# Pacing of the feed-forward weight-magnitude steps on the Vector engine during the first batch's V phase

A Trainium2 kernel in raw Bass, reviewed for correctness before it was run.

## The reference

~~~python
import numpy as np
import jax
import jax.numpy as jnp
def _softmax(x, axis=-1):
    return jax.nn.softmax(x, axis=axis)
def _gelu(x):
    return jax.nn.gelu(x, approximate=True)
def _silu(x):
    return jax.nn.silu(x)
def _sigmoid(x):
    return jax.nn.sigmoid(x)
def _layernorm(x, axis=-1, eps=1e-05):
    m = jnp.mean(x, axis=axis, keepdims=True)
    v = jnp.var(x, axis=axis, keepdims=True)
    return (x - m) / jnp.sqrt(v + eps)
def _scatter_add(tgt, idx, src, axis=0):
    return tgt.at[idx].add(src)
def _segment_sum(src, seg, n):
    return jax.ops.segment_sum(src, seg, n)
kernel_name = 'mk_flamingo_gated_d1_seqx_r4_ab5aec'
def setup_inputs(seed: int=0):
    np.random.seed(seed)
    _w = jnp.asarray
    def _rec_inputs():
        import jax
        import jax.numpy as jnp
        _rk = jax.random.key(seed)
        x = -0.0003929 + 0.9999 * jax.random.normal(jax.random.fold_in(_rk, 1), (4, 512, 512), jnp.float32)
        _lenS = 512 - jax.random.randint(jax.random.fold_in(_rk, 7), (4,), 0, max(1, 512 // 4) + 1, jnp.int32)
        _lenS2 = 1024 - jax.random.randint(jax.random.fold_in(_rk, 8), (4,), 0, max(1, 1024 // 4) + 1, jnp.int32)
        _ctx_2048P = jax.random.normal(jax.random.fold_in(_rk, 11), (4, 16, 512), jnp.float32)
        _ctx_2048c = jax.random.dirichlet(jax.random.fold_in(_rk, 511), 0.3 * jnp.ones((16,), jnp.float32), (4, 1024))
        _ctx_2048t = jnp.einsum('bsk,bkd->bsd', _ctx_2048c, _ctx_2048P)
        _ctx_2048t = _ctx_2048t * jax.lax.rsqrt(jnp.mean(jnp.square(_ctx_2048t)) + 1e-12) * 0.953939
        ctx_2048 = -0.000514642 + 1.00011 * (_ctx_2048t + 0.3 * jax.random.normal(jax.random.fold_in(_rk, 611), (4, 1024, 512), jnp.float32))
        _g = jax.random.normal(jax.random.fold_in(_rk, 9001), (2, 1), jnp.float32)
        _g = jnp.sign(_g) * jnp.maximum(jnp.abs(_g), 1.0) + (_g == 0) * 1.0
        g_xattn = _g[0]
        g_ffn = _g[1]
        return (x, ctx_2048, g_xattn, g_ffn)
    x, ctx_2048, g_xattn, g_ffn = _rec_inputs()
    def _L0_xattn_setup():
        import jax, jax.numpy as jnp
        import numpy as np
        NUM_HEADS = 16
        def _qdq(x):
            s = jnp.maximum(jnp.max(jnp.abs(x), axis=-1, keepdims=True) / 127.0, 1e-08)
            return jnp.clip(jnp.round(x / s), -127.0, 127.0) * s
        key = jax.random.key(seed)
        ks = jax.random.split(key, 8)
        B, N, M, D = (2, 1024, 128, 512)
        w_std = 0.02
        return {'x': jax.random.normal(ks[0], (B, N, D), jnp.float32), 'cond': jax.random.normal(ks[1], (B, M, D), jnp.float32), 'wq': jax.random.normal(ks[2], (D, D), jnp.float32) * w_std, 'bq': jax.random.normal(ks[3], (D,), jnp.float32) * w_std, 'wkv': jax.random.normal(ks[4], (2 * D, D), jnp.float32) * w_std, 'bkv': jax.random.normal(ks[5], (2 * D,), jnp.float32) * w_std, 'wp': jax.random.normal(ks[6], (D, D), jnp.float32) * w_std, 'bp': jax.random.normal(ks[7], (D,), jnp.float32) * w_std}
    _L0_xattn_all = _L0_xattn_setup()
    _L0_xattn_in = {k: v for k, v in _L0_xattn_all.items() if k in ('wq', 'bq', 'wkv', 'bkv', 'wp', 'bp')}
    del _L0_xattn_all
    def _L0_ffn_setup():
        import jax, jax.numpy as jnp
        import numpy as np
        B, S, H, I = (1, 64, 512, 1536)
        def _quantized_matmul(x, w, scale):
            wq = w.astype(jnp.float8_e4m3fn).astype(x.dtype)
            y = jnp.einsum('bsi,io->bso', x, wq)
            return y * scale
        key = jax.random.key(seed)
        ks = jax.random.split(key, 7)
        return {'x': jax.random.normal(ks[0], (B, S, H), dtype=jnp.float32), 'gate_w': jax.random.normal(ks[1], (H, I), dtype=jnp.float32) * 0.02, 'up_w': jax.random.normal(ks[2], (H, I), dtype=jnp.float32) * 0.02, 'down_w': jax.random.normal(ks[3], (I, H), dtype=jnp.float32) * 0.02, 'gate_scale': jax.random.uniform(ks[4], (I,), dtype=jnp.float32, minval=0.5, maxval=1.5), 'up_scale': jax.random.uniform(ks[5], (I,), dtype=jnp.float32, minval=0.5, maxval=1.5), 'down_scale': jax.random.uniform(ks[6], (H,), dtype=jnp.float32, minval=0.5, maxval=1.5)}
    _L0_ffn_all = _L0_ffn_setup()
    _L0_ffn_in = {k: v for k, v in _L0_ffn_all.items() if k in ('gate_w', 'up_w', 'down_w', 'gate_scale', 'up_scale', 'down_scale')}
    del _L0_ffn_all
    return {'x': x, 'ctx_2048': ctx_2048, 'g_xattn': g_xattn, 'g_ffn': g_ffn, 'L0_xattn_wq': _L0_xattn_in['wq'], 'L0_xattn_bq': _L0_xattn_in['bq'], 'L0_xattn_wkv': _L0_xattn_in['wkv'], 'L0_xattn_bkv': _L0_xattn_in['bkv'], 'L0_xattn_wp': _L0_xattn_in['wp'], 'L0_xattn_bp': _L0_xattn_in['bp'], 'L0_ffn_gate_w': _L0_ffn_in['gate_w'], 'L0_ffn_up_w': _L0_ffn_in['up_w'], 'L0_ffn_down_w': _L0_ffn_in['down_w'], 'L0_ffn_gate_scale': _L0_ffn_in['gate_scale'], 'L0_ffn_up_scale': _L0_ffn_in['up_scale'], 'L0_ffn_down_scale': _L0_ffn_in['down_scale']}
def reference(x, ctx_2048, g_xattn, g_ffn, L0_xattn_wq, L0_xattn_bq, L0_xattn_wkv, L0_xattn_bkv, L0_xattn_wp, L0_xattn_bp, L0_ffn_gate_w, L0_ffn_up_w, L0_ffn_down_w, L0_ffn_gate_scale, L0_ffn_up_scale, L0_ffn_down_scale):
    import jax
    import jax.numpy as jnp
    def _L0_xattn_ref(x, cond, wq, bq, wkv, bkv, wp, bp):
        import jax, jax.numpy as jnp
        import numpy as np
        NUM_HEADS = 16
        def _qdq(x):
            s = jnp.maximum(jnp.max(jnp.abs(x), axis=-1, keepdims=True) / 127.0, 1e-08)
            return jnp.clip(jnp.round(x / s), -127.0, 127.0) * s
        B, N, C = x.shape
        M = cond.shape[1]
        H = NUM_HEADS
        Dh = C // H
        q = _qdq(x) @ _qdq(wq).T + bq
        kv = cond @ wkv.T + bkv
        k, v = jnp.split(kv, 2, axis=-1)
        q = q.reshape(B, N, H, Dh)
        k = k.reshape(B, M, H, Dh)
        v = v.reshape(B, M, H, Dh)
        scale = 1.0 / np.sqrt(Dh)
        attn = jax.nn.softmax(jnp.einsum('bnhd,bmhd->bhnm', q, k) * scale, axis=-1)
        o = jnp.einsum('bhnm,bmhd->bnhd', attn, v).reshape(B, N, C)
        out = _qdq(o) @ _qdq(wp).T + bp
        return out
    def _L0_ffn_ref(x, gate_w, up_w, down_w, gate_scale, up_scale, down_scale):
        import jax, jax.numpy as jnp
        import numpy as np
        B, S, H, I = (1, 64, 512, 1536)
        def _quantized_matmul(x, w, scale):
            wq = w.astype(jnp.float8_e4m3fn).astype(x.dtype)
            y = jnp.einsum('bsi,io->bso', x, wq)
            return y * scale
        gate = jax.nn.silu(_quantized_matmul(x, gate_w, gate_scale))
        up = _quantized_matmul(x, up_w, up_scale)
        fuse = gate * up
        return _quantized_matmul(fuse, down_w, down_scale)
    x = x + jnp.tanh(g_xattn[0]) * _L0_xattn_ref(_layernorm(x, axis=-1), ctx_2048, L0_xattn_wq, L0_xattn_bq, L0_xattn_wkv, L0_xattn_bkv, L0_xattn_wp, L0_xattn_bp)
    x = x + jnp.tanh(g_ffn[0]) * _L0_ffn_ref(_layernorm(x, axis=-1), L0_ffn_gate_w, L0_ffn_up_w, L0_ffn_down_w, L0_ffn_gate_scale, L0_ffn_up_scale, L0_ffn_down_scale)
    return x
_drawn_inputs = setup_inputs
def setup_inputs(seed=0):
    import zlib
    import numpy as np
    out = dict(_drawn_inputs(seed))
    spreads = {}
    factors = {'L0_xattn_wq': 8.0, 'L0_xattn_bq': 173.902, 'L0_xattn_bkv': 7.759, 'L0_xattn_bp': 3.729}
    for name, (base, spread) in spreads.items():
        noise = np.random.default_rng([zlib.crc32(name.encode()), seed]).standard_normal(out[name].shape)
        drawn = base * np.exp(spread * noise) if base else spread * noise
        out[name] = jnp.asarray(drawn.astype(out[name].dtype))
    for name, factor in factors.items():
        out[name] = (out[name] * factor).astype(out[name].dtype)
    return out
~~~

## The kernel before

This version passed the check below.

Parts that the change does not touch are left out, as marked.

~~~python
from contextlib import ExitStack
import numpy as np
import concourse.bass as bass
from concourse import mybir
ALU = mybir.AluOpType
ACT = mybir.ActivationFunctionType
AX = mybir.AxisListType
F32 = mybir.dt.float32
F16 = mybir.dt.float16
BF16 = mybir.dt.bfloat16
U16 = mybir.dt.uint16
P = 128
B, N, C = 4, 512, 512
M = 1024
H, DH = 16, 32
F = 1536
HG = P // DH
G = H // HG
CT, NT, MT, FT = C // P, N // P, M // P, F // P
SCALE = 1.0 / float(np.sqrt(DH))
EPS = 1e-5
ROUND = 1.5 * 2.0 ** 23
CMAX = 60000.0
A_RING = (5, 6, 7, 0, 1, 2)
A_SEQ = ["SX"] + [f"XT{c}" for c in range(CT)] + [f"Q{c}" for c in range(CT)] + [f"K{n}" for n in range(8)]
A_SEQ0 = A_SEQ[9:] + A_SEQ[:9] + [f"V{m}" for m in range(MT)]
HI_SEQ = [n for n in A_SEQ if n[0] in "QK"]
HI_SEQ0 = [n for n in A_SEQ0 if n[0] in "QK"]
D_SEQ_LAST = (["DEN"] + [f"O{t}" for t in range(NT)] + [f"OQT{c}" for c in range(CT)]
              + [f"PROJ{t}" for t in range(NT)] + [f"X2T{c}" for c in range(CT)]
              + [f"GU{i}" for i in range(2 * FT)] + [f"DOWN{t}" for t in range(NT)])
D_SEQ = (["V0"] + D_SEQ_LAST[0:5] + ["V1", "V2", "V3"] + D_SEQ_LAST[5:9] + ["V4"] + D_SEQ_LAST[9:13]
         + ["V5", "V6", "V7"] + D_SEQ_LAST[13:])
PIECES0 = {"V5": 4, "V6": 6, "V7": 6}
PIECES = {"K5": 4, "K6": 4, "K7": 5}
S_RING = (0, 1, 2)
M_RING = (3, 4)
M_GROUP = HG * NT * 2 + 1
M_USES = G * M_GROUP
O_BANKS, DEN_BANK = (5, 6), 7
UNITS = G * MT
MAX_PLAN = (6, 6, 5, 5, 5, 5, 0, 0)
SHIFT_UNIT = 6
P_SLOTS = 8
SLOTS = (0, 1, 2, 0)
CTX_CHUNK = 256
CHUNKS = M // CTX_CHUNK
WCH = 512
W_STEPS = 3 * (C * F // P // WCH)
W_EARLY = W_STEPS // 3
STACK_DMAS = 6 * HG
DVE_WQ = 26
DVE_SETUP = 55
DVE_STEPS = 48
# ... lines 55 to 64 left out
D_FREES = sum(map(by_dve, D_SEQ))
# ... lines 66 to 94 left out
def build(nc, ctxT, x, wq, wkvT, wp, gate_w, up_w, down_w, bqT, bkT, bv, bp, gsT, usT, ds,
          g_x, g_f, out):
    with ExitStack() as ctx:
        def sb(name, shape, dt=F32):
            return ctx.enter_context(nc.sbuf_tensor(name, shape, dt))
        def sem(name):
            return ctx.enter_context(nc.semaphore(name))
        ps = ctx.enter_context(nc.psum_tensor("ps", [P, 8, 512], F32))
# ... lines 103 to 389 left out
                    act.wait_ge(oy_ready, b * NT + t + 1)
                    nc.scalar.activation(oq[:, t, :], onrm[:, t, :], ACT.Copy, bias=-ROUND).then_inc(oq_ready, 1)
                for c in range(CT):
                    act.wait_ge(d_full, d_full_count(b, last, f"OQT{c}"))
                    nc.scalar.copy(xqT[:, c, :], bank(d_bank(last, f"OQT{c}"), dt=BF16)[:, 0:N]).then_inc(oqt_copied, 1)
                for c in range(CT):
                    act.wait_ge(d_full, d_full_count(b, last, f"X2T{c}"))
                    nc.scalar.copy(x2T[:, 0, c, :], bank(d_bank(last, f"X2T{c}"))).then_inc(x2_hi, 1)
                def f_split(i):
                    act.wait_ge(fu_ready, b * FT + i + 1)
                    nc.scalar.copy(f2[:, 0, i, :], fus[:, i % 2, :]).then_inc(f_hi, 1)
                for i in range(FT):
                    name = f"GU{2 * i}"
                    act.wait_ge(d_full, d_full_count(b, last, name))
                    if i >= 2:
                        act.wait_ge(fu_ready, b * FT + i - 1)
                    nc.scalar.activation(tmp[:, i % 2, :], bank(d_bank(last, name)), ACT.Silu,
                                         scale=gs_c[:, i:i + 1]).then_inc(silu_done, 1)
                    if i >= 1:
                        f_split(i - 1)
                f_split(FT - 1)
            batches(act, body)
        @block.vector
        def _(dve):
            step = Steps(dve, dve_step, DVE_STEPS)
            setup = [0]
            def chain(ins, wait=True):
                ins.then_inc(dve_setup, 1)
                setup[0] += 1
                if wait:
                    dve.wait_ge(dve_setup, setup[0])
            def quantise_weight(dst_scale):
                tiles = range(CT)
                for t in tiles:
                    chain(nc.vector.tensor_reduce(small[:, t:t + 1], wst[:, t, :], AX.X, ALU.max,
                                                  apply_absolute_value=True), t == CT - 1)
                chain(nc.vector.tensor_scalar(dst_scale[:, :], small[:, 0:CT], 1.0 / 127.0, 1e-8, ALU.mult, ALU.max))
                chain(nc.vector.reciprocal(small[:, CT:2 * CT], dst_scale[:, :]))
                for t in tiles:
                    w = wst[:, t, :]
                    chain(nc.vector.tensor_scalar(w, w, small[:, CT + t:CT + t + 1], 127.0, ALU.mult, ALU.min))
                    chain(nc.vector.tensor_scalar(w, w, -127.0, ROUND, ALU.max, ALU.add))
                    chain(nc.vector.tensor_scalar(wrows[:, t, :], w, -ROUND, None, ALU.add), t == CT - 1)
            def scales(step, src):
                for t in range(NT):
                    n = step.mark(nc.vector.tensor_reduce(am[:, t:t + 1], src[:, t, :], AX.X, ALU.max,
                                                          apply_absolute_value=True))
                step.wait(n)
                n = step.mark(nc.vector.tensor_scalar(sx[:, :], am[:, :], 1.0 / 127.0, 1e-8, ALU.mult, ALU.max))
                step.wait(n)
                step.wait(step.mark(nc.vector.reciprocal(rs[:, :], sx[:, :])))
            def rounded(step, src):
                n = [step.mark(nc.vector.tensor_scalar(src[:, t, :], src[:, t, :], rs[:, t:t + 1], 127.0,
                                                       ALU.mult, ALU.min)) for t in range(NT)]
                for t in range(NT):
                    step.wait(n[t])
                    yield t, nc.vector.tensor_scalar(src[:, t, :], src[:, t, :], -127.0, ROUND, ALU.max, ALU.add)
            def statistics(step, src, after=None):
                for t in range(NT):
                    if after:
                        step.wait(after[t])
                    n = step.mark(nc.vector.bn_stats(st6[:, t, :], src[:, t, :]))
                step.wait(n)
                nc.vector.memset(small[:, 8:9], 0.0)
                for t in range(NT):
                    m = step.mark(nc.vector.bn_aggr(mv[:, t, :], st6[:, t, :]))
                step.wait(m)
                nc.vector.tensor_scalar(mv[:, :, 1], mv[:, :, 1], EPS, None, ALU.add).then_inc(var_ready, 1)
            def normalised(dst, src):
                return [nc.vector.tensor_scalar(dst[:, t, :], src[:, t, :], mv[:, t, 0:1], rstd[:, t:t + 1],
                                                ALU.subtract, ALU.mult) for t in range(NT)]
            def x_integers(step, b):
                for ins in normalised(xs, xs):
                    ins.then_inc(xn_ready, 1)
                yield
                dve.wait_ge(xn_ready, b * NT + NT)
                scales(step, xs)
                yield
                ends = [step.mark(ins) for _, ins in rounded(step, xs)]
                yield
                for t in range(NT):
                    step.wait(ends[t])
                    nc.vector.tensor_scalar(xq[:, t, :], xs[:, t, :], -ROUND, None, ALU.add).then_inc(xq_ready, 1)
                dve.wait_ge(xq_ready, b * NT + 1)
                for t in range(NT):
                    nc.vector.tensor_scalar(diag[:, t * P:(t + 1) * P], identf[:, :], sx[:, t:t + 1], None,
                                            ALU.mult).then_inc(diag_ready, 1)
            def k_low(b, first, n):
                ct, half = divmod(n, 2)
                cols = slice(half * 512, (half + 1) * 512)
                dve.wait_ge(a_hi, hi_count(b, first, f"K{n}"))
                nc.vector.scalar_tensor_tensor(out=klo[:, ct, cols], in0=bank(a_bank(first, f"K{n}")),
                                               scalar=bk_c[:, ct:ct + 1], in1=khi[:, ct, cols],
                                               op0=ALU.add, op1=ALU.subtract).then_inc(a_free, 1)
            dve.wait_ge(split_hi, CT)
            for c in range(CT):
                chain(nc.vector.tensor_tensor(wkv_lo[:, c, 0:C], wkst[:, c, 0:C], wkv_hi[:, c, 0:C], ALU.subtract), False)
            for c in range(CT):
                dve.wait_ge(split_hi, CT + c + 1)
                chain(nc.vector.tensor_tensor(ctx_lo[:, c, :], cst[:, c, :], ctx_hi[:, c, :], ALU.subtract), False)
            pre = Steps(dve, pre_step, 0)
            dve.wait_ge(xs_in, 16)
            statistics(pre, xs)
            dve.wait_ge(wq_in, 16)
            quantise_weight(sw_q)
            assert setup[0] == DVE_WQ, setup[0]
            dve.wait_ge(rstd_ready, 1)
            dve.wait_ge(pool_setup, 7)
            for n, _ in enumerate(x_integers(pre, 0)):
                pass
            dve.wait_ge(consts_in, 9 * 16)
            for n in range(8):
                k_low(0, True, n)
            dve.wait_ge(pe_setup, 1)
            chain(nc.vector.tensor_copy(wqT[:, :, :].rearrange("p (a c) n -> p a c n", a=2),
                                        ps[:, 3:5, :].bitcast(BF16).rearrange("p a (c n) -> p a c n", c=2)))
            dve.wait_ge(split_hi, 3 * CT)
            for c in range(CT):
                chain(nc.vector.tensor_tensor(wkv_lo[:, c, C:2 * C], wkst[:, c, C:2 * C], wkv_hi[:, c, C:2 * C],
                                              ALU.subtract), False)
            def projection_weights():
                dve.wait_ge(wp_in, 16)
                quantise_weight(sw_p)
                for t in range(CT):
                    chain(nc.vector.tensor_scalar(wdiag[:, t * P:(t + 1) * P], identf[:, :], sw_p[:, t:t + 1], None,
                                                  ALU.mult), False)
                dve.wait_ge(pe_setup, 2)
                chain(nc.vector.tensor_copy(wpT[:, 0:2, :], ps[:, 3, :].bitcast(BF16).rearrange("p (c n) -> p c n", c=2)))
                chain(nc.vector.tensor_copy(wpT[:, 2:4, :], w_bank2()))
                assert setup[0] == DVE_SETUP, setup[0]
            def w_bank2():
                return ps[:, 4, :].bitcast(BF16).rearrange("p (c n) -> p c n", c=2)
            w_next = [0]
            def w_magnitudes():
                k = w_next[0]
                if k == W_STEPS:
                    return
                w_next[0] += 1
                dve.wait_ge(w_loaded[k % 2], 16 * (k // 2 + 1))
                if k >= 2:
                    dve.wait_ge(w_done, k - 1)
                nc.vector.tensor_scalar(w_mag[:, k % 2, :].bitcast(U16),
                                        w_in[:, k % 2, :].bitcast(U16).rearrange("p (n h) -> p n h", h=2)[:, :, 1],
                                        0x7F80, None, ALU.bitwise_and).then_inc(w_mask, 1)
                dve.wait_ge(w_mask, k + 1)
                nc.vector.tensor_scalar(w_mag[:, k % 2, :], w_mag[:, k % 2, :], 2.0 ** -6, 1.5 * 2.0 ** 20,
                                        ALU.max, ALU.mult).then_inc(w_magnitude, 1)
            def piece_max(b, g, i):
                u = g * M_GROUP + i
                j, t, half = i // (NT * 2), i // 2 % NT, i % 2
                dve.wait_ge(m_full, b * M_USES + u + 1)
                nc.vector.tensor_reduce(mx[:, j, t, half:half + 1], bank(M_RING[u % 2]), AX.X,
                                        ALU.max).then_inc(m_free, 1)
            def shifts(b, g):
                u = g * M_GROUP + M_GROUP - 1
                dve.wait_ge(m_free, (b * G + g + 1) * (M_GROUP - 1))
                n = step.mark(nc.vector.tensor_tensor(
                    cm[:, :, :].rearrange("p t j -> p j t"), mx[:, :, :, 0], mx[:, :, :, 1], ALU.max))
                step.wait(n)
                nc.vector.tensor_scalar(cm[:, :, :], cm[:, :, :], CMAX, -CMAX, ALU.min,
                                        ALU.max).then_inc(cm_ready, 1)
                dve.wait_ge(m_full, b * M_USES + u + 1)
                nc.vector.tensor_scalar(crow[0:HG, g % 2, :], bank(M_RING[u % 2], HG), -1.0, None,
                                        ALU.mult).then_inc(crow_ready, 1)
            def body(b, first, last):
                step.batch(b)
                def v_tile(full, count, bank_no, free, mt):
                    dve.wait_ge(full, count)
                    nc.vector.tensor_tensor(vv[:, mt, :], bank(bank_no), bv_bc[:, :], ALU.add).then_inc(free, 1)
                def next_v(*tiles):
                    for mt in tiles:
                        if not last:
                            v_tile(d_full, d_full_count(b, last, f"V{mt}"), d_bank(last, f"V{mt}"), d_free, mt)
                for name in (A_SEQ0[8:] if first else A_SEQ):
                    n = int(name[-1]) if name != "SX" else 0
                    src = bank(a_bank(first, name))
                    if name == "SX":
                        dve.wait_ge(a_full, a_count(b, first, name))
                        nc.vector.tensor_copy(sx_bc, src).then_inc(a_free, 1)
                    elif name[:2] == "XT":
                        dve.wait_ge(a_full, a_count(b, first, name))
                        nc.vector.tensor_copy(xqT[:, n, :], bank(a_bank(first, name), dt=BF16)[:, 0:N]).then_inc(a_free, 1)
                    elif name[0] == "Q":
                        if n == 0:
                            dve.wait_ge(a_free, a_count(b, first, "SX"))
                        dve.wait_ge(a_full, a_count(b, first, name))
                        if n >= 2:
                            dve.wait_ge(a_free, a_count(b, first, f"Q{n - 2}"))
                        nc.vector.scalar_tensor_tensor(
                            out=qt[:, n % 2, :], in0=src, scalar=sw_q[:, n:n + 1], in1=sx_bc,
                            op0=ALU.mult, op1=ALU.mult).then_inc(qt_ready, 1)
                        dve.wait_ge(a_hi, hi_count(b, first, name))
                        nc.vector.scalar_tensor_tensor(out=qlo[:, n, :], in0=qt[:, n % 2, :], scalar=bq_c[:, n:n + 1],
                                                       in1=qhi[:, n, :], op0=ALU.add, op1=ALU.subtract).then_inc(a_free, 1)
                        if first and n == CT - 1:
                            projection_weights()
                    elif name[0] == "K":
                        k_low(b, first, n)
                    else:
                        v_tile(a_full, a_count(b, first, name), a_bank(first, name), a_free, n)
                        w_magnitudes()
                    for i in pieces_of(first, name):
                        piece_max(b, 0, i)
                for i in pieces_of(first, None):
                    piece_max(b, 0, i)
                    if first and i % 4 == 3 and w_next[0] < W_EARLY:
                        w_magnitudes()
                shifts(b, 0)
                for u in range(UNITS):
                    g, t = divmod(u, MT)
                    if g + 1 < G:
                        for i in unit_pieces(t):
                            piece_max(b, g + 1, i)
                        if t == SHIFT_UNIT:
                            shifts(b, g + 1)
                    if first and u >= MT:
                        w_magnitudes()
                next_v(0)
                dve.wait_ge(d_full, d_full_count(b, last, "DEN"))
                for t in range(NT):
                    m = nc.vector.reciprocal(rden[:, t, :].rearrange("p (g j) -> p g j", g=G),
                                             bank(d_bank(last, "DEN"))[:, t * P:(t + 1) * P].rearrange(
                                                 "p (j r) -> p r j", j=HG)[:, 0:G, :])
                m.then_inc(d_free, 1)
                dve.wait_ge(d_free, d_free_count(b, last, "DEN"))
                for t in range(NT):
                    name = f"O{t}"
                    dve.wait_ge(d_full, d_full_count(b, last, name))
                    nc.vector.tensor_tensor(onrm[:, t, :].rearrange("p (h d) -> p h d", h=H),
                                            bank(d_bank(last, name)).rearrange("p (h d) -> p h d", h=H),
                                            rden[:, t, :].unsqueeze(2).broadcast_to([P, H, DH]),
                                            ALU.mult).then_inc(d_free, 1)
                dve.wait_ge(d_free, d_free_count(b, last, f"O{NT - 1}"))
                scales(step, onrm)
                for t, ins in rounded(step, onrm):
                    ins.then_inc(oy_ready, 1)
                next_v(1, 2, 3)
                dve.wait_ge(x_biased, b * NT + NT)
                next_v(4)
                x1_steps = []
                for t in range(NT):
                    name = f"PROJ{t}"
                    dve.wait_ge(d_full, d_full_count(b, last, name))
                    if t >= 2:
                        step.wait(x1_steps[t - 2])
                    nc.vector.scalar_tensor_tensor(out=tmp[:, t % 2, :], in0=bank(d_bank(last, name)),
                                                   scalar=sx[:, t:t + 1], in1=swp_bc[:, :],
                                                   op0=ALU.mult, op1=ALU.mult).then_inc(d_free, 1)
                    dve.wait_ge(d_free, d_free_count(b, last, name))
                    x1_steps.append(step.mark(nc.vector.tensor_tensor(xres[:, t, :], xres[:, t, :], tmp[:, t % 2, :],
                                                                      ALU.add)))
                statistics(step, xres, x1_steps)
                next_v(5, 6)
                dve.wait_ge(rstd_ready, b * 2 + 2)
                for ins in normalised(x2, xres):
                    ins.then_inc(x2_ready, 1)
                next_v(7)
                for c in range(CT):
                    dve.wait_ge(x2_hi, b * CT + c + 1)
                    nc.vector.tensor_tensor(x2T[:, 1, c, :], bank(d_bank(last, f"X2T{c}")), x2T[:, 0, c, :],
                                            ALU.subtract).then_inc(d_free, 1)
                ahead = None
                for i in range(FT):
                    name = f"GU{2 * i + 1}"
                    dve.wait_ge(d_full, d_full_count(b, last, name))
                    dve.wait_ge(silu_done, b * FT + i + 1)
                    if i >= 2:
                        dve.wait_ge(f_ready, b * FT + i - 1)
                    nc.vector.scalar_tensor_tensor(out=fus[:, i % 2, :], in0=bank(d_bank(last, name)),
                                                   scalar=us_c[:, i:i + 1], in1=tmp[:, i % 2, :],
                                                   op0=ALU.mult, op1=ALU.mult).then_inc(fu_ready, 1)
                    if not last:
                        if i == 0:
                            dve.wait_ge(xs_in, (b + 2) * 16)
                            statistics(step, xs)
                        elif i == 3:
                            dve.wait_ge(rstd_ready, b * 2 + 3)
                            ahead = x_integers(step, b + 1)
                            next(ahead)
                        elif ahead is not None and i in (5, 6, 8):
                            next(ahead, None)
                for t in range(NT):
                    name = f"DOWN{t}"
                    dve.wait_ge(d_full, d_full_count(b, last, name))
                    if t >= 2:
                        dve.wait_ge(x_done, b * NT + t - 1)
                    nc.vector.tensor_tensor(tmp[:, t % 2, :], bank(d_bank(last, name)), ds_bc[:, :],
                                            ALU.mult).then_inc(d_free, 1)
                    dve.wait_ge(d_free, d_free_count(b, last, name))
                    nc.vector.tensor_tensor(xres[:, t, :], xres[:, t, :], tmp[:, t % 2, :], ALU.add).then_inc(x_done, 1)
            batches(dve, body)
        @block.tensor
        def _(pe):
            def turn(out, blocks, last=None):
                for k, r in enumerate(blocks):
                    ident = identf if r.dtype == F32 else identb
                    mm = nc.tensor.transpose(out[:, k * P:(k + 1) * P], r, ident[:, :])
                if last is not None:
                    mm.then_inc(last, 1)
                return mm
            def turn_weights():
                for c in range(CT):
                    out = bank(3 + c // 2, dt=BF16)[:, (c % 2) * C:(c % 2 + 1) * C]
                    mm = turn(out, [wrows[:, t, c * P:(c + 1) * P] for t in range(CT)])
                mm.then_inc(pe_setup, 1)
            def pair(out, terms, last):
                for k, (l, r) in enumerate(terms):
                    mm = nc.tensor.matmul(out, l, r, start=(k == 0), stop=(k == len(terms) - 1))
                mm.then_inc(last, 1)
            def v_product(out, mt, last):
                m = slice(mt * P, (mt + 1) * P)
                pair(out, [t for k in range(CT) for t in (
                    (ctx_hi[:, k, m], wkv_hi[:, k, C:2 * C]), (ctx_lo[:, k, m], wkv_hi[:, k, C:2 * C]),
                    (ctx_hi[:, k, m], wkv_lo[:, k, C:2 * C]))], last)
            def m_wait(b, u):
                u -= 2
                if u < 0:
                    return
                g, i = divmod(u, M_GROUP)
                if i == M_GROUP - 1:
                    pe.wait_ge(crow_ready, b * G + g + 1)
                else:
                    pe.wait_ge(m_free, (b * G + g) * (M_GROUP - 1) + i + 1)
            def stack_count(b, g):
                return (b * 2 + g // 3 + 1 if SLOTS[g] == 0 else b + 1) * STACK_DMAS * 16
            def piece(b, g, i):
                u = g * M_GROUP + i
                j, t, half = i // (NT * 2), i // 2 % NT, i % 2
                if i == 0:
                    pe.wait_ge(stack_in[SLOTS[g]], stack_count(b, g))
                m_wait(b, u)
                nc.tensor.matmul(bank(M_RING[u % 2]), qst[0:96, SLOTS[g], j, t * P:(t + 1) * P],
                                 kst[0:96, SLOTS[g], j, half * 512:(half + 1) * 512], start=True, stop=True
                                 ).then_inc(m_full, 1)
            def turn_shifts(b, g):
                u = g * M_GROUP + M_GROUP - 1
                m_wait(b, u)
                pe.wait_ge(cm_ready, b * G + g + 1)
                for t in range(NT):
                    mm = nc.tensor.transpose(bank(M_RING[u % 2], HG)[:, t * P:(t + 1) * P], cm[:, t, :], identf[:, :])
                mm.then_inc(m_full, 1)
            def score(b, u, j):
                g, t = divmod(u, MT)
                if t == 0 and j == 0:
                    pe.wait_ge(shift_in, 16 * (b * G + g + 1))
                i = u * HG + j
                if i >= 3:
                    pe.wait_ge(exp_done, b * UNITS * HG + i - 2)
                nc.tensor.matmul(bank(S_RING[i % 3]), kst[0:97, SLOTS[g], j, t * P:(t + 1) * P],
                                 qst[0:97, SLOTS[g], j, :], start=True, stop=True).then_inc(s_full, 1)
            def values(b, u):
                g, t = divmod(u, MT)
                pe.wait_ge(exp_done, b * UNITS * HG + (u + 1) * HG)
                if t == 0 and g >= 2:
                    pe.wait_ge(o_out, b * G + g - 1)
                for j in range(HG):
                    h = g * HG + j
                    mm = nc.tensor.matmul(ps[j * DH:(j + 1) * DH, O_BANKS[g % 2], :],
                                          vv[:, t, h * DH:(h + 1) * DH], prob[:, (u * HG + j) % P_SLOTS, :],
                                          start=(t == 0), stop=(t == MT - 1))
                if t == MT - 1:
                    mm.then_inc(o_full, 1)
            def sums(b, u):
                g = u // MT
                for j in range(HG):
                    mm = nc.tensor.matmul(ps[j * DH:(j + 1) * DH, DEN_BANK, :], esel[:, g, :],
                                          prob[:, (u * HG + j) % P_SLOTS, :],
                                          start=(u == 0), stop=(u == UNITS - 1))
                mm.then_inc(p_used, 1)
            def k_product(b, first, n):
                ct, half = divmod(n, 2)
                o, m = slice(ct * P, (ct + 1) * P), slice(half * 512, (half + 1) * 512)
                pair(bank(a_bank(first, f"K{n}")), [t for k in range(CT) for t in (
                    (wkv_hi[:, k, o], ctx_hi[:, k, m]), (wkv_hi[:, k, o], ctx_lo[:, k, m]),
                    (wkv_lo[:, k, o], ctx_hi[:, k, m]))], a_full)
            def a_wait(b, first, name):
                seq = A_SEQ0 if first else A_SEQ
                n = seq.index(name) - len(A_RING)
                if n >= 0:
                    pe.wait_ge(a_free, a_count(b, first, seq[n]))
                elif not first and A_RING[n] in (1, 2):
                    pe.wait_ge(d_free, b * D_FREES - (3 if A_RING[n] == 1 else 2))
            pe.wait_ge(split_hi, 2 * CT)
            pe.wait_ge(dve_setup, 2 * CT)
            for n in range(8):
                a_wait(0, True, f"K{n}")
                k_product(0, True, n)
                if n == 5:
                    pe.wait_ge(pool_setup, 7)
                    pe.wait_ge(dve_setup, DVE_WQ)
                    turn_weights()
            def body(b, first, last):
                for name in (A_SEQ0[8:] if first else A_SEQ):
                    n = int(name[-1]) if name != "SX" else 0
                    out = bank(a_bank(first, name))
                    if name == "SX":
                        pe.wait_ge(diag_ready, (b + 1) * NT)
                        a_wait(b, first, name)
                        for t in range(NT):
                            mm = nc.tensor.matmul(out[:, t * P:(t + 1) * P], onesf[:, :],
                                                  diag[:, t * P:(t + 1) * P], start=True, stop=True)
# ... lines 791 to 917 left out
def kernel(**inputs):
# ... lines 919 to 943 left out
    for name, v in laid.items():
        v = np.ascontiguousarray(v)
        arrays[f"in_{name}"] = v
        args[name] = nc.dram_tensor(f"in_{name}", v.shape, mybir.dt.from_np(v.dtype), kind="ExternalInput").ap()
    out = nc.dram_tensor("out", (B, N, C), F32, kind="ExternalOutput").ap()
# ... lines 949 to 952 left out
~~~

## The change

The feed-forward weights are rounded to fp8 precision in 36 streamed chunks. The Vector engine masks out each chunk's exponent and forms a rounding magnitude between its other work in the first batch. The change runs that step after only four of the eight V tiles, so that the Vector engine returns PSUM banks and starts the score-maximum pieces sooner. The other steps are left to the trailing pieces and the attention units.

~~~diff
--- before.py
+++ after.py
@@ -586,9 +586,10 @@
                     elif name[0] == "K":
                         k_low(b, first, n)
                     else:
                         v_tile(a_full, a_count(b, first, name), a_bank(first, name), a_free, n)
-                        w_magnitudes()
+                        if n in (0, 1, 3, 5):
+                            w_magnitudes()
                     for i in pieces_of(first, name):
                         piece_max(b, 0, i)
                 for i in pieces_of(first, None):
                     piece_max(b, 0, i)
~~~

## The check

The check is the build for the chip, then a run in the instruction-level simulator with its race detector on. The run must end, and the outputs must be finite and agree with the reference within bounds. The ways it can end:

A. it passes
B. a data race: two accesses to the same memory (SBUF, PSUM or DRAM) that nothing orders, a PSUM bank conflict among them
C. a semaphore race: a wait that different increments can meet, or an increment or clear that is not ordered with a wait and can change what the wait sees
D. deadlock or hang: instructions wait on each other for ever, whether the build finds the cycle, the simulator stops, or the run times out
E. NaN or inf turns up in an output or on the way
F. wrong values: finite, but they differ from the reference by more than the check allows
G. a read of memory that was never written or still holds another tile's data, or an access out of bounds
H. the build refuses the kernel: no space, an operand or instruction that the hardware rules do not allow, or a check of the builder such as low-precision accumulation
I. the chip stops the program with an error

## The review, before the run

**What the change touches.** `w_magnitudes()` handles chunk `k = w_next[0]`. It waits for `w_loaded[k % 2]`, then for `w_done >= k - 1`, writes `w_mag[:, k % 2, :]`, and increments `w_mask` and `w_magnitude`. The change alters only where and how often it is called.

**Order inside one step: safe.**
- Reuse of `w_mag` is gated by `dve.wait_ge(w_done, k - 1)`.
- The read of `w_in` is gated by `w_loaded[k % 2]` at `16 * (k // 2 + 1)`.
- The second instruction's in-place read is gated by `dve.wait_ge(w_mask, k + 1)`.
- All three depend on `k` and not on the call site, so moving a call adds no race and no semaphore ambiguity.

**V tiles and pieces: safe.**
- `v_tile` still increments `a_free` once for each of the eight tiles.
- `piece_max` still runs in the same order with the same `m_full` and `m_free` counts.
- `DVE_STEPS` and `DVE_SETUP` do not count these calls, because `w_magnitudes` uses neither `step.mark` nor `chain`.

**Number of steps required.** `W_STEPS = 3 * (C * F // P // WCH)` = 3 * (512 * 1536 / 128 / 512) = 3 * 12 = 36. `W_EARLY` is 12.

**Number of calls before the change.**
- `A_SEQ0[8:]` is SX, XT0–3, Q0–3, V0–V7. The `else` branch ran for the eight V tiles, giving 8.
- `PIECES0` spends 4 + 6 + 6 = 16 of the 32 pieces of group 0 (`M_GROUP` is 33, the last use being the shift transpose). `piece_max` needs its pieces in order, so the trailing loop covers 16..31. `i % 4 == 3` holds at 19, 23, 27 and 31, giving 4 and reaching `W_EARLY` = 12.
- `if first and u >= MT` runs for units 8..31, giving 24.
- The sum is 36, exactly `W_STEPS`, with no slack.

**Number of calls after the change.**
- `n in (0, 1, 3, 5)` gives 4.
- The trailing loop still gives only 4. Its guard `w_next[0] < W_EARLY` is an upper limit and does not catch up: it never makes a second call at one piece, and there are only four qualifying pieces. `w_next` is 8 there instead of 12.
- The units give 24.
- The sum is 32. Chunks 32, 33, 34 and 35 are never processed.

**Whether anything makes up the four.** The whole Vector block is visible. The unit call requires `first`, and later batches use `A_SEQ`, which has no V entries, so the `else` branch is never reached again. No drain loop follows the units, and no assertion checks `w_next[0] == W_STEPS` at build time. The early return at `k == W_STEPS` guards only against too many calls.

**Consequence.** `w_magnitude` stops at 32. The consumer that finishes each chunk and raises `w_done` is in the omitted code. It must wait for `w_magnitude` to reach 33 for chunk 32, and no instruction supplies that increment. The last four chunks belong to the final third, probably `down_w`. The Tensor engine needs the complete weights before DOWN, so its wait cannot be met in batch 0. The Vector engine then stops at `d_full` for DOWN0. If the stalled consumer also feeds `x_biased` or `f_ready`, the stop comes earlier. If that engine has the first `W_EARLY` steps ahead of other work, it could come during the first attention group.

**Other outcomes.** If the matmuls did not wait for the weights, unwritten SBUF would be read; a kernel this strict about counts is unlikely to lack that wait. Numerics, shapes and dtypes are unchanged, and no operand is new.

**Least trusted place.** The new condition `if n in (0, 1, 3, 5):`, set against the fixed 4 + 24 calls that follow it.

Chances: A 3%, B 1%, C 1%, D 90%, E 1%, F 1%, G 2%, H 1%, I 0%.

Forecast: D.

## The result

The version deadlocked.

~~~text
DeadlockException: Deadlock detected!
simulate(): machine quiescent with 24 timeline(s) still parked — deadlock:
  core 0 I-10259: parked on DeviceAcquire { device: Engine { engine: Activation, component: WAIT_STAGE }, role: OTHER, parts: DeviceParts { mask: 65535, mode: 0 } }
  core 0 I-1273: parked on SemWait { wait: SyncWait { sync_type: semaphore, id: 155, ant_name: Some("d_full"), wait_mode: sem_ge_imm, wait_value: Some(22), wait_reg: None }, receive_overhead_ns: 8 }
  core 0 I-1275: parked on DeviceAcquire { device: Engine { engine: Activation, component: WAIT_STAGE }, role: OTHER, parts: DeviceParts { mask: 65535, mode: 0 } }
  core 0 I-1277: parked on DeviceAcquire { device: Engine { engine: Activation, component: WAIT_STAGE }, role: OTHER, parts: DeviceParts { mask: 65535, mode: 0 } }
  core 0 I-1279: parked on DeviceAcquire { device: Engine { engine: Activation, component: WAIT_STAGE }, role: OTHER, parts: DeviceParts { mask: 65535, mode: 0 } }
  core 0 I-1281: parked on DeviceAcquire { device: Engine { engine: Activation, component: WAIT_STAGE }, role: OTHER, parts: DeviceParts { mask: 65535, mode: 0 } }
  core 0 I-1283: parked on DeviceAcquire { device: Engine { engine: Activation, component: WAIT_STAGE }, role: OTHER, parts: DeviceParts { mask: 65535, mode: 0 } }
  core 0 I-1285: parked on DeviceAcquire { device: Engine { engine: Activation, component: WAIT_STAGE }, role: OTHER, parts: DeviceParts { mask: 65535, mode: 0 } }
  core 0 I-1287: parked on DeviceAcquire { device: Engine { engine: Activation, component: WAIT_STAGE }, role: OTHER, parts: DeviceParts { mask: 65535, mode: 0 } }
  core 0 I-172: parked on SemWait { wait: SyncWait { sync_type: semaphore, id: 127, ant_name: Some("x_done"), wait_mode: sem_ge_imm, wait_value: Some(4), wait_reg: None }, receive_overhead_ns: 0 }
  core 0 I-3317: parked on SemWait { wait: SyncWait { sync_type: semaphore, id: 134, ant_name: Some("rstd_ready"), wait_mode: sem_ge_imm, wait_value: Some(2), wait_reg: None }, receive_overhead_ns: 7 }
  core 0 I-3318: parked on DeviceAcquire { device: Engine { engine: DVE, component: WAIT_STAGE }, role: OTHER, parts: DeviceParts { mask: 65535, mode: 0 } }
  core 0 I-3319: parked on DeviceAcquire { device: Engine { engine: DVE, component: WAIT_STAGE }, role: OTHER, parts: DeviceParts { mask: 65535, mode: 0 } }
  core 0 I-3320: parked on DeviceAcquire { device: Engine { engine: DVE, component: WAIT_STAGE }, role: OTHER, parts: DeviceParts { mask: 65535, mode: 0 } }
[cut]
~~~

## The repair

A later version passed the same check. Against the failing version:

~~~diff
--- before.py
+++ after.py
@@ -597,19 +597,21 @@
                         w_magnitudes()
                 shifts(b, 0)
                 for u in range(UNITS):
                     g, t = divmod(u, MT)
                     if g + 1 < G:
                         for i in unit_pieces(t):
                             piece_max(b, g + 1, i)
                         if t == SHIFT_UNIT:
                             shifts(b, g + 1)
-                    if first and u >= MT:
+                    if first and g > 0:
+                        w_magnitudes()
+                    if first and g == G - 1:
                         w_magnitudes()
                 next_v(0)
                 dve.wait_ge(d_full, d_full_count(b, last, "DEN"))
                 for t in range(NT):
                     m = nc.vector.reciprocal(rden[:, t, :].rearrange("p (g j) -> p g j", g=G),
                                              bank(d_bank(last, "DEN"))[:, t * P:(t + 1) * P].rearrange(
                                                  "p (j r) -> p r j", j=HG)[:, 0:G, :])
                 m.then_inc(d_free, 1)
                 dve.wait_ge(d_free, d_free_count(b, last, "DEN"))
~~~

## Why

**The fault.** The Vector engine must run `w_magnitudes()` once for each of `W_STEPS` = 3 * (512 * 1536 / 128 / 512) = 36 weight chunks. All its calls lie in the first batch. Before the change there were exactly as many as needed:

- 8 after the V tiles (`A_SEQ0` ends with V0 to V7).
- 4 in the trailing pieces. `PIECES0` uses 16 of the 32 pieces of group 0. Taking the trailing pieces to be 16 to 31, as the pieces' order demands, `i % 4 == 3` holds at 19, 23, 27 and 31.
- 24 in the attention units, since `if first and u >= MT` covers units 8 to 31.

The line `if n in (0, 1, 3, 5):` reduces the first group to 4, and nothing adds the missing calls elsewhere. The bound `w_next[0] < W_EARLY` only limits the trailing calls. The sum is 32, so `w_magnitude` stops at 32 and chunks 32 to 35 get no increment. The code has no later call, because other batches have `first` false and their `A_SEQ` holds no V entry.

**How the message arises.** In Vector order, the 32 calls end with the unit loop. After it come DEN, the O and PROJ work, `statistics(step, xres, x1_steps)` and `next_v(5, 6)`, and then `dve.wait_ge(rstd_ready, b * 2 + 2)`. In batch 0 that asks for 2, which is the printed wait of I-3317.

The engine that raises `rstd_ready` is in omitted code, but it can be narrowed down. Scalar's printed stream goes from the OQT copies straight to the X2T copies with no such step between them. Vector is the waiter, the Tensor engine writes only to PSUM, and the Sync engine does not compute. That leaves GpSimd, by inference. If GpSimd also finishes the weight chunks and has chunk 32 ahead of the second `rstd`, it waits there for a `w_magnitude` of 33 and never raises `rstd_ready`. Vector's earlier increments cannot satisfy that wait, and no later one exists.

The other printed waits follow from this. `d_full` at 22 is X2T0: counting `D_SEQ`, V0 is 1, DEN 2, O0–O3 3–6, V1–V3 7–9, OQT 10–13, V4 14, PROJ 15–18, V5–V7 19–21. X2T needs `x2`, which Vector writes after its parked wait. `x_done` at 4 needs the DOWN steps, which come later still.

**The repair.** The added lines `if first and g == G - 1:` and its `w_magnitudes()` are the cure. They give units 24 to 31 a second call, raising the calls offered to 4 + 4 + 24 + 8 = 40. The 36th falls in unit 29, and the early return at `k == W_STEPS` absorbs the four spare. The missing increments are really issued, and the version passed.

Rewriting `u >= MT` as `g > 0` changes nothing: both mean units 8 to 31. The repair keeps the thinned V phase.

**Not settled.** The list of parked instructions is cut, so no line shows the wait on `w_magnitude` itself, nor which engine holds it. That this consumer precedes the second `rstd` in its stream is inferred from where Vector stopped.

## On a chip

It should hang on a chip as well: the printed code contains no instruction that could supply the last four increments, so a wait for them could never be met. The Trainium skill's page "Debugging Trainium Hangs" gives unsatisfiable semaphore waits as a cause of kernel hangs and says an execute that outlives the timeout fails. Not run on a chip.

## The review in hindsight

The review was right, and the deciding step was the total over all call sites: "The sum is 36, exactly `W_STEPS`, with no slack", then "The sum is 32." It also asked whether anything could make up the four, and closed that with `first`, `A_SEQ` and the upper-limit guard.

Its prediction of the stopping place was off. It put Vector at `d_full` for DOWN0, or earlier through `x_biased` or `f_ready`, or possibly during the first attention group. Vector in fact passed its `x_biased` wait and stopped at `rstd_ready` 2. The finishing engine's code is omitted, so the exact place could not be read. Still, the printed Scalar stream has no `rstd` step between OQT and X2T, so `rstd_ready` also belonged among the candidates.

## What to carry to other kernels

When a fixed amount of work is spread as single steps over several call sites, add up the calls over every site and trip and compare the sum with the total, whenever any site gains a condition. A guard that returns at the total protects against too many calls and says nothing about too few, so a build-time assertion that the counter has reached its total would expose a shortfall (not run here). The stop may appear at a wait with another name: here the printed Vector wait was `rstd_ready`, not the weight semaphore.
